# Attention and FFN kernel: item schedule reordered, context transposes double-buffered, and the routing-rank matmuls moved out of the item banks into the attention-output bank

A Trainium2 kernel in raw Bass, reviewed for correctness before it was run.

## The reference

~~~python
import numpy as np
import jax
import jax.numpy as jnp
def _softmax(x, axis=-1):
    return jax.nn.softmax(x, axis=axis)
def _gelu(x):
    return jax.nn.gelu(x, approximate=True)
def _silu(x):
    return jax.nn.silu(x)
def _sigmoid(x):
    return jax.nn.sigmoid(x)
def _layernorm(x, axis=-1, eps=1e-05):
    m = jnp.mean(x, axis=axis, keepdims=True)
    v = jnp.var(x, axis=axis, keepdims=True)
    return (x - m) / jnp.sqrt(v + eps)
def _scatter_add(tgt, idx, src, axis=0):
    return tgt.at[idx].add(src)
def _segment_sum(src, seg, n):
    return jax.ops.segment_sum(src, seg, n)
kernel_name = 'mk_xattn_ffn_d1_seqx_r4_7d5f06'
def setup_inputs(seed: int=0):
    np.random.seed(seed)
    _w = jnp.asarray
    def _rec_inputs():
        import jax
        import jax.numpy as jnp
        _rk = jax.random.key(seed)
        x = -0.0002928 + 1 * jax.random.normal(jax.random.fold_in(_rk, 1), (32, 256, 256), jnp.float32)
        _lenS = 256 - jax.random.randint(jax.random.fold_in(_rk, 7), (32,), 0, max(1, 256 // 4) + 1, jnp.int32)
        _lenS2 = 256 - jax.random.randint(jax.random.fold_in(_rk, 8), (32,), 0, max(1, 256 // 4) + 1, jnp.int32)
        _ctx_1024P = jax.random.normal(jax.random.fold_in(_rk, 11), (32, 16, 256), jnp.float32)
        _ctx_1024c = jax.random.dirichlet(jax.random.fold_in(_rk, 511), 0.3 * jnp.ones((16,), jnp.float32), (32, 256))
        _ctx_1024t = jnp.einsum('bsk,bkd->bsd', _ctx_1024c, _ctx_1024P)
        _ctx_1024t = _ctx_1024t * jax.lax.rsqrt(jnp.mean(jnp.square(_ctx_1024t)) + 1e-12) * 0.953939
        ctx_1024 = -1.39393e-06 + 0.999914 * (_ctx_1024t + 0.3 * jax.random.normal(jax.random.fold_in(_rk, 611), (32, 256, 256), jnp.float32))
        _validS = jnp.arange(256)[None, :] < _lenS[:, None]
        _validS2 = jnp.arange(256)[None, :] < _lenS2[:, None]
        _causal = jnp.tril(jnp.ones((256, 256), dtype=bool))
        mask_BxS2_bf0 = jnp.logical_not(jnp.ones((32, 256), dtype=bool))
        return (x, ctx_1024, mask_BxS2_bf0)
    x, ctx_1024, mask_BxS2_bf0 = _rec_inputs()
    def _L0_xattn_setup():
        import jax, jax.numpy as jnp
        import numpy as np
        DIM = 256
        HEADS = 16
        DIM_HEAD = 64
        INNER = HEADS * DIM_HEAD
        B, N = (2, 512)
        SCALE = DIM_HEAD ** (-0.5)
        key = jax.random.key(seed)
        ks = jax.random.split(key, 9)
        s_in = 1.0 / np.sqrt(DIM)
        s_inner = 1.0 / np.sqrt(INNER)
        return {'q': jax.random.normal(ks[0], (B, N, DIM), jnp.float32), 'k': jax.random.normal(ks[1], (B, N, DIM), jnp.float32), 'v': jax.random.normal(ks[2], (B, N, DIM), jnp.float32), 'Wq': jax.random.normal(ks[3], (DIM, INNER), jnp.float32) * s_in, 'Wk': jax.random.normal(ks[4], (DIM, INNER), jnp.float32) * s_in, 'Wv': jax.random.normal(ks[5], (DIM, INNER), jnp.float32) * s_in, 'Wo': jax.random.normal(ks[6], (INNER, DIM), jnp.float32) * s_inner, 'bo': jax.random.normal(ks[7], (DIM,), jnp.float32) * s_inner, 'mask': jnp.zeros((B, N), dtype=bool)}
    _L0_xattn_all = _L0_xattn_setup()
    _L0_xattn_in = {k: v for k, v in _L0_xattn_all.items() if k in ('Wq', 'Wk', 'Wv', 'Wo', 'bo')}
    del _L0_xattn_all
    def _L0_ffn_setup():
        import jax, jax.numpy as jnp
        import numpy as np
        B, K, D = (128, 32, 256)
        E = 32
        H = int(D * 0.25)
        def _rsqrt_uniform(key, shape, d):
            bound = d ** (-0.5)
            return jax.random.uniform(key, shape, jnp.float32, -bound, bound)
        key = jax.random.key(seed)
        ks = jax.random.split(key, 7)
        return {'x': jax.random.normal(ks[0], (B, K, D), jnp.float32), 'router_w': _rsqrt_uniform(ks[1], (E, D), D), 'router_b': _rsqrt_uniform(ks[2], (E,), D), 'weights1': _rsqrt_uniform(ks[3], (E, D, H), H), 'bias1': _rsqrt_uniform(ks[4], (E, H), H), 'weights2': _rsqrt_uniform(ks[5], (E, H, D), D), 'bias2': _rsqrt_uniform(ks[6], (E, D), D)}
    _L0_ffn_all = _L0_ffn_setup()
    _L0_ffn_in = {k: v for k, v in _L0_ffn_all.items() if k in ('router_w', 'router_b', 'weights1', 'bias1', 'weights2', 'bias2')}
    del _L0_ffn_all
    return {'x': x, 'ctx_1024': ctx_1024, 'mask_BxS2_bf0': mask_BxS2_bf0, 'L0_xattn_Wq': _L0_xattn_in['Wq'], 'L0_xattn_Wk': _L0_xattn_in['Wk'], 'L0_xattn_Wv': _L0_xattn_in['Wv'], 'L0_xattn_Wo': _L0_xattn_in['Wo'], 'L0_xattn_bo': _L0_xattn_in['bo'], 'L0_ffn_router_w': _L0_ffn_in['router_w'], 'L0_ffn_router_b': _L0_ffn_in['router_b'], 'L0_ffn_weights1': _L0_ffn_in['weights1'], 'L0_ffn_bias1': _L0_ffn_in['bias1'], 'L0_ffn_weights2': _L0_ffn_in['weights2'], 'L0_ffn_bias2': _L0_ffn_in['bias2']}
def reference(x, ctx_1024, mask_BxS2_bf0, L0_xattn_Wq, L0_xattn_Wk, L0_xattn_Wv, L0_xattn_Wo, L0_xattn_bo, L0_ffn_router_w, L0_ffn_router_b, L0_ffn_weights1, L0_ffn_bias1, L0_ffn_weights2, L0_ffn_bias2):
    import jax
    import jax.numpy as jnp
    def _L0_xattn_ref(q, k, v, Wq, Wk, Wv, Wo, bo, mask):
        import jax, jax.numpy as jnp
        import numpy as np
        DIM = 256
        HEADS = 16
        DIM_HEAD = 64
        INNER = HEADS * DIM_HEAD
        B, N = (2, 512)
        SCALE = DIM_HEAD ** (-0.5)
        b, n, _ = q.shape
        h, d = (HEADS, DIM_HEAD)
        def split_heads(x):
            return x.reshape(b, n, h, d).transpose(0, 2, 1, 3)
        qh = split_heads(q @ Wq)
        kh = split_heads(k @ Wk)
        vh = split_heads(v @ Wv)
        dots = jnp.einsum('bhid,bhjd->bhij', qh, kh) * SCALE
        mask_value = -jnp.finfo(dots.dtype).max
        dots = jnp.where(mask[:, None, None, :], mask_value, dots)
        causal = jnp.triu(jnp.ones((n, n), dtype=bool), k=1)
        dots = jnp.where(causal[None, None, :, :], mask_value, dots)
        attn = jax.nn.softmax(dots, axis=-1)
        out = jnp.einsum('bhij,bhjd->bhid', attn, vh)
        out = out.transpose(0, 2, 1, 3).reshape(b, n, h * d)
        return out @ Wo + bo
    def _L0_ffn_ref(x, router_w, router_b, weights1, bias1, weights2, bias2):
        import jax, jax.numpy as jnp
        import numpy as np
        B, K, D = (128, 32, 256)
        E = 32
        H = int(D * 0.25)
        def _rsqrt_uniform(key, shape, d):
            bound = d ** (-0.5)
            return jax.random.uniform(key, shape, jnp.float32, -bound, bound)
        b, k, d = x.shape
        x_flat = x.reshape(-1, d)
        n = x_flat.shape[0]
        logits = x_flat @ router_w.T + router_b
        routed_idx = jnp.argmax(logits, axis=-1)
        def expert_mlp(w1, b1, w2, b2):
            h = jax.nn.relu(x_flat @ w1 + b1)
            return jax.nn.relu(h @ w2 + b2)
        y_all = jax.vmap(expert_mlp)(weights1, bias1, weights2, bias2)
        out_flat = y_all[routed_idx, jnp.arange(n)]
        return out_flat.reshape(b, k, d)
    x = x + _L0_xattn_ref(_layernorm(x, axis=-1), ctx_1024, ctx_1024, L0_xattn_Wq, L0_xattn_Wk, L0_xattn_Wv, L0_xattn_Wo, L0_xattn_bo, mask_BxS2_bf0)
    x = x + _L0_ffn_ref(_layernorm(x, axis=-1), L0_ffn_router_w, L0_ffn_router_b, L0_ffn_weights1, L0_ffn_bias1, L0_ffn_weights2, L0_ffn_bias2)
    return x
_drawn_inputs = setup_inputs
def setup_inputs(seed=0):
    import zlib
    import numpy as np
    out = dict(_drawn_inputs(seed))
    spreads = {}
    factors = {'L0_ffn_bias1': 6.571}
    for name, (base, spread) in spreads.items():
        noise = np.random.default_rng([zlib.crc32(name.encode()), seed]).standard_normal(out[name].shape)
        drawn = base * np.exp(spread * noise) if base else spread * noise
        out[name] = jnp.asarray(drawn.astype(out[name].dtype))
    for name, factor in factors.items():
        out[name] = (out[name] * factor).astype(out[name].dtype)
    return out
~~~

## The kernel before

This version passed the check below.

Parts that the change does not touch are left out, as marked.

~~~python
import numpy as np
import concourse.bass as bass
import concourse.mybir as mybir
F32 = mybir.dt.float32
F32R = mybir.dt.float32r
BF16 = mybir.dt.bfloat16
I32 = mybir.dt.int32
U32 = mybir.dt.uint32
U8 = mybir.dt.uint8
ALU = mybir.AluOpType
ACT = mybir.ActivationFunctionType
AX = mybir.AxisListType
B, N, D, H, DH = 32, 256, 256, 16, 64
INNER = H * DH
E, FH = 32, 64
PAIRS = H // 2
STEPS = B * PAIRS
TOK = B * N
PAGES = (TOK - (E - 1) + 127) // 128 + (E - 1)
ROW = 260
C_MEAN, C_RSTD, C_ID, C_EXP = 256, 257, 258, 259
GRP = 5
NRT, NFW, NFX, NFO = 4, 12, 4, 8
NFH = 3
NGRP = PAGES // GRP
WCOL = 128 + 256 + 1
FLT_MAX = float(np.finfo(np.float32).max)
EPS = 1e-5
ITEMS = [("v", 2), ("v", 3), ("x2T", 0), ("xT", 0), ("cT", 0), ("lg", 0), ("v", 0), ("v", 1)]
AHEAD = 3
SLOTS = 4
NXR = 3
FIRST, LAST = -12, STEPS + 18
def items_of(i):
    row, k = i // PAIRS, i % PAIRS
    out = []
    if k == 7:
        out.append(("rk", row - 2, 0))
    if 0 <= i + AHEAD < STEPS:
        out.append(("qk", (i + AHEAD) // PAIRS, (i + AHEAD) % PAIRS))
    kind, idx = ITEMS[k]
    out.append((kind, row - 2 if kind in ("x2T", "lg") else row if kind == "v" and idx >= 2 else row + 1, idx))
    return [it for it in out if 0 <= it[1] < B]
def attention_ffn_kernel(nc, x, ctx, mask, wq, wk, wv, wo, bo, rwt, rb, fw, out):
    from contextlib import ExitStack
    x_v = x.rearrange("b (t p) d -> b p t d", p=128)
    c_v = ctx.rearrange("b (t p) d -> b p t d", p=128)
    out_v = out.rearrange("b n d -> (b n) d")
    order = [it for i in range(FIRST, LAST) for it in items_of(i)]
    seq = {it: n for n, it in enumerate(order)}
    with ExitStack() as c:
        def sb(name, shape, dt=F32):
            return c.enter_context(nc.sbuf_tensor(name, shape, dt))
        def sem(name):
            return c.enter_context(nc.semaphore(name))
        pages = nc.dram_tensor("pages", [PAGES * 128, ROW], F32, kind="Internal").ap()
        pages_g = pages.rearrange("(g p) c -> p g c", p=128)
        W = {n: (sb(n + "h", [128, 2, INNER], F32R), sb(n + "l", [128, 2, INNER], F32R)) for n in ("q", "k", "v")}
        WO = (sb("woh", [128, PAIRS, D], F32R), sb("wol", [128, PAIRS, D], F32R))
        RWT = sb("rwt", [128, 2, E])
        RB = sb("rb", [128, 2, E])
        BO = sb("bo", [128, 2, D])
        ident = sb("ident", [128, 128])
        tri = sb("tri", [128, 128], BF16)
        ones = sb("ones", [128, 128], BF16)
        iota = sb("iota", [128, E])
        iota_i = sb("iotai", [128, E], I32)
        mhalf = sb("mhalf", [128, 2])
        onesf = sb("onesf", [128, E])
        pre = sb("pre", [128, ROW])
        X = sb("x", [128, 2, 2, D])
        CT = sb("ct", [128, 2, 2, D])
        XBO = sb("xbo", [128, 2, 2, D])
        XH = sb("xh", [128, 2, D])
        XT = (sb("xth", [128, 2, 2, N], F32R), sb("xtl", [128, 2, 2, N], F32R))
        CTT = (sb("ctth", [128, 2, N], F32R), sb("cttl", [128, 2, N], F32R))
        QK = sb("qk", [128, SLOTS, 4, N], F32R)
        QK2 = sb("qk2", [128, SLOTS, 2, 2, N], F32R)
        V = sb("v", [128, 2, 2, INNER])
        PBT = sb("pbt", [128, 2, 2, 2, 386])
        PB, PT = PBT[:, 0, :, :, :], PBT[:, 1, :, :, :]
        OT = (sb("oth", [128, 2, N], F32R), sb("otl", [128, 2, N], F32R))
        MK = sb("mk", [128, 2, N], U8)
        MF = sb("mf", [128, N])
        MN = sb("mn", [128, N])
        M = sb("m", [128, 2, 384])
        DG = sb("dg", [128, 2, 128])
# ... lines 88 to 92 left out
        XR = sb("xr", [128, NXR, 2, ROW])
        XX = sb("xx", [128, 2, 2, D])
        XH2, X2T = XX[:, 0, :, :], XX[:, 1, :, :]
        LG = sb("lg", [128, 2, E])
# ... lines 97 to 99 left out
        OH = sb("oh", [128, 2, E], BF16)
        RK = sb("rk", [128, 2, E])
# ... lines 102 to 118 left out
        RT = [a.rearrange("p (g c) -> p g c", g=GRP) for a in parts(v_flat, GRP * ROW, 3) + parts(pbt_flat, GRP * ROW, 1)]
        FW = parts(pbt_flat, WCOL, 4, GRP * ROW) + parts(ct_flat, WCOL, 2) + parts(xbo_flat, WCOL, 2) + parts(xr_flat, WCOL, 4)
        FX = parts(xx_flat, D, 4)
        FXT, FHT = parts(x_flat, D, 2), parts(x_flat, 128, NFH, 2 * D)
        FO = [MF[:, :], MN[:, :], DG[:, :, :].rearrange("p j n -> p (j n)")] + parts(M[:, :, :].rearrange("p j n -> p (j n)"), D, 3) + parts(XH[:, :, :].rearrange("p t d -> p (t d)"), D, 2)
        PIECES = [("q", 0), ("k", 0), ("v", 0), ("q", 1), ("k", 1), ("v", 1), ("o", 0)]
        STG = [v_flat[:, 0:1024], v_flat[:, 1024:2048], pbt_flat[:, 0:1024], pbt_flat[:, 1024:2048], pbt_flat[:, 2048:3072],
               xx_flat[:, :], v_flat[:, 2048:4096]]
        def piece(k, part):
            n, half = PIECES[k]
            if n == "o":
                return STG[k].rearrange("p (c n) -> p c n", c=PAIRS), WO[part][:, :, :]
            return STG[k].rearrange("p (c n) -> p c n", c=2), W[n][part][:, :, half * 512:half * 512 + 512]
        PS = c.enter_context(nc.psum_tensor("ps", [128, 8, 512], F32))
        B_S, B_PT, B_O, B_WO, B_IT = 0, 2, 4, 5, 6
        l_w = [sem(f"l_w{k}") for k in range(len(PIECES))]
        l_qk = [sem(f"l_qk{j}") for j in range(SLOTS)]
        l_c = [sem(f"l_c{j}") for j in range(5)]
        l_x, l_ct, l_mk = ([sem(f"{n}{j}") for j in range(2)] for n in ("l_x", "l_ct", "l_mk"))
        l_pre = [sem(f"l_pre{j}") for j in range(NGRP)]
        p_s, p_it, p_pt, p_pv, p_wo = (sem(n) for n in ("p_s", "p_it", "p_pt", "p_pv", "p_wo"))
        a_w, a_ex, a_pt, a_oh, a_xt, a_ct, a_qk, a_v, a_x2t = (
            sem(n) for n in ("a_w", "a_ex", "a_pt", "a_oh", "a_xt", "a_ct", "a_qk", "a_v", "a_x2t"))
        (v_c, v_w, v_mx, v_rc, v_pn, v_ol, v_xt, v_ct, v_st, v_xh, v_dg, v_x2, v_s2, v_xh2, v_lg, v_oh, v_cn, v_sc, v_ad, v_t, v_ql, v_fx) = (
            sem(n) for n in ("v_c", "v_w", "v_mx", "v_rc", "v_pn", "v_ol", "v_xt", "v_ct", "v_st", "v_xh", "v_dg", "v_x2", "v_s2", "v_xh2",
                             "v_lg", "v_oh", "v_cn", "v_sc", "v_ad", "v_t", "v_ql", "v_fx"))
        g_c, g_rs, g_xb, g_m, g_r2, g_id, g_nd, g_a, g_t = (
            sem(n) for n in ("g_c", "g_rs", "g_xb", "g_m", "g_r2", "g_id", "g_nd", "g_a", "g_t"))
        g_sc = [[sem(f"g_sc{j}{t}") for t in range(2)] for j in range(NXR)]
        f_rt = [sem(f"f_rt{j}") for j in range(NRT)]
        f_w = [sem(f"f_w{j}") for j in range(NFW)]
        f_o = [sem(f"f_o{j}") for j in range(NFO)]
        fv_x, fp_t, fa_t, fp_h, fa_h, fp_y, fv_o, fv_1 = (
            sem(n) for n in ("fv_x", "fp_t", "fa_t", "fp_h", "fa_h", "fp_y", "fv_o", "fv_1"))
        def waiter(eng):
            seen = {}
            def need(s, n):
                if n > seen.get(s.name, 0):
                    seen[s.name] = n
                    eng.wait_ge(s, n)
            return need
        def evacuated(n):
            if n < 0:
                return []
            kind, b, idx = order[n]
            return {"xT": [(a_xt, b + 1), (v_xt, b + 1)], "cT": [(a_ct, b + 1), (v_ct, b + 1)],
                    "qk": [(a_qk, PAIRS * b + idx + 1), (v_ql, PAIRS * b + idx + 1)], "v": [(a_v, 4 * b + idx + 1)],
                    "x2T": [(a_x2t, b + 1)], "lg": [(v_lg, b + 1)], "rk": [(v_cn, 2 * b + 2)]}[kind]
        def bank_of(it):
            return B_IT + seq[it] % 2
        def jobs(i, k):
            b, r = divmod(i - k, PAIRS)
            return b if r == 0 and 0 <= b < B else None
        SPLITS = {-5: (0, 1), -3: (2,), -2: (3, 4), -1: (5, 6)}
        K_ST1, K_RS1, K_XH = -10, -9, -8
        K_LOAD, K_M, K_DG, K_XB = -13, -6, -4, -3
        K_X2, K_XH2, K_LG, K_PG, K_SCAN, K_ADDR = 11, 17, 21, 23, 24, 25
        block = c.enter_context(nc.Block())
        @block.sync
        def _(sp):
            need = waiter(sp)
            def load(b):
                j = b % 2
                if b >= 2:
                    need(v_xh, 2 * (b - 1))
                    need(g_xb, b - 1)
                sp.dma_start(X[:, j, :, :], x_v[b]).then_inc(l_x[j], 16)
                if b >= 2:
                    need(p_it, seq[("cT", b - 2, 0)] + 1)
                sp.dma_start(CT[:, j, :, :], c_v[b]).then_inc(l_ct[j], 16)
                if b >= 2:
                    need(g_m, 4 * (b - 1))
                sp.dma_start(MK[:, j, :], mask[b].partition_broadcast(128)).then_inc(l_mk[j], 16)
            def spread(i):
                j = i % SLOTS
                need(v_ql, i + 1)
                need(p_s, 2 * (i - SLOTS + 1))
                for h in range(2):
                    own, other = slice(64 * h, 64 * h + 64), slice(64 - 64 * h, 128 - 64 * h)
                    sp.dma_start(QK2[own, j, h, :, :].bitcast(F32), QK[own, j, 0:2, :].bitcast(F32)).then_inc(l_qk[j], 16)
                    sp.dma_start(QK2[other, j, h, :, :].bitcast(F32), QK[own, j, 0:4:3, :].bitcast(F32)).then_inc(l_qk[j], 16)
            def weights(k):
                n, half = PIECES[k]
                src = {"q": wq, "k": wk, "v": wv, "o": wo}[n].rearrange("(c p) n -> p c n", p=128)
                sp.dma_start(piece(k, 0)[0], src if n == "o" else src[:, :, half * 512:half * 512 + 512]).then_inc(l_w[k], 16)
            load(0)
            for k in range(len(PIECES)):
# ... lines 206 to 247 left out
        def _(pe):
            need = waiter(pe)
            need(g_c, 12)
            def product(dst, stat, mov, first, last):
                (sh, sl), (mh, ml) = stat, mov
                pe.matmul(dst, sh, mh, start=first, stop=False)
                pe.matmul(dst, sh, ml, start=False, stop=False)
                return pe.matmul(dst, sl, mh, start=False, stop=last)
            def item(it):
# ... lines 257 to 260 left out
                for s, v in evacuated(n - 2):
                    need(s, v)
                if kind in ("xT", "cT"):
                    if kind == "xT":
                        need(v_xh, 2 * (b + 1))
                        src = XH[:, :, :]
                    else:
                        need(l_ct[j], 16 * (b // 2 + 1))
                        src = CT[:, j, :, :]
                    for ch in range(2):
                        for t in range(2):
                            ins = pe.transpose(bank[:, ch * 256 + t * 128:ch * 256 + t * 128 + 128],
                                               src[:, t, ch * 128:ch * 128 + 128], ident[:, :])
                elif kind == "qk":
                    need(v_w, 2 if idx < 4 else 5)
                    need(v_xt, b + 1)
                    need(v_ct, b + 1)
                    for s, (w, a) in enumerate((("q", XT), ("k", CTT))):
                        for ch in range(2):
                            ins = product(bank[:, s * N:s * N + N],
                                          [t[:, ch, idx * 128:idx * 128 + 128] for t in W[w]],
                                          [t[:, j, ch, :] if w == "q" else t[:, ch, :] for t in a], ch == 0, ch == 1)
                elif kind == "v":
                    t, half = idx % 2, idx // 2
                    need(v_w, 3 if half == 0 else 6)
                    need(v_ct, b + 1)
                    for ch in range(2):
                        ins = product(bank, [a[:, ch, t * 128:t * 128 + 128] for a in CTT],
                                      [w[:, ch, half * 512:half * 512 + 512] for w in W["v"]], ch == 0, ch == 1)
                elif kind == "x2T":
                    need(v_xh2, 2 * (b + 1))
                    for ch in range(2):
                        for t in range(2):
                            ins = pe.transpose(bank[:, ch * 256 + t * 128:ch * 256 + t * 128 + 128],
                                               XH2[:, t, ch * 128:ch * 128 + 128], ident[:, :])
                elif kind == "lg":
                    need(l_c[2], 16)
                    need(a_x2t, b + 1)
                    for t in range(2):
                        for ch in range(2):
                            ins = pe.matmul(bank[:, t * E:t * E + E], X2T[:, ch, t * 128:t * 128 + 128], RWT[:, ch, :],
                                            start=ch == 0, stop=ch == 1)
                else:
                    need(v_oh, 2 * (b + 1))
                    pe.matmul(bank[:, 0:E], tri[:, :], OH[:, 0, :], start=True, stop=True)
                    pe.matmul(bank[:, E:2 * E], tri[:, :], OH[:, 1, :], start=True, stop=False)
                    pe.matmul(bank[:, E:2 * E], ones[:, :], OH[:, 0, :], start=False, stop=True)
                    pe.matmul(bank[:, 2 * E:3 * E], ones[:, :], OH[:, 0, :], start=True, stop=False)
                    ins = pe.matmul(bank[:, 2 * E:3 * E], ones[:, :], OH[:, 1, :], start=False, stop=True)
                ins.then_inc(p_it, 1)
            def scores(i):
                j = i % SLOTS
                need(l_qk[j], 64 * (i // SLOTS + 1))
                need(v_mx, 4 * i)
                for qb in range(2):
                    q, n = slice(qb * 128, qb * 128 + 128), 128 + 128 * qb
                    for h in range(2):
                        pe.matmul(PS[:, B_S + h, qb * 128:qb * 128 + n], QK2[:, j, h, 0, q], QK2[:, j, h, 1, 0:n], start=True, stop=False)
                    for h in range(2):
                        r = slice(64 * h, 64 * h + 64)
                        ins = pe.matmul(PS[:, B_S + h, qb * 128:qb * 128 + n], QK[r, j, 2, q], QK[r, j, 1, 0:n], start=False, stop=True)
                        if qb == 1:
                            ins.then_inc(p_s, 1)
            def transposes(i):
                for h in range(2):
                    need(v_pn, 4 * i + 2 * h + 2)
                    need(a_pt, 2 * (i - 1) + h + 1)
                    for k in range(3):
                        ins = pe.transpose(PS[:, B_PT + h, k * 128 + k // 2:k * 128 + k // 2 + 128],
                                           PB[:, i % 2, h, k * 128:k * 128 + 128], ident[:, :])
                    ins.then_inc(p_pt, 1)
            def values(i):
                b, p = divmod(i, PAIRS)
                j = b % 2
                need(a_oh, i)
                need(v_ol, i)
                need(a_pt, 2 * i + 2)
                need(v_c, 6)
                need(a_v, 4 * b + (2 if p < 4 else 4))
                for k in range(2):
                    for h in range(2):
                        col = (2 * p + h) * 64
                        ins = pe.matmul(PS[64 * h:64 * h + 64, B_O, 128 * k:N + 1], V[:, j, k, col:col + 64],
                                        PT[:, i % 2, h, 257 * k:257 + 129 * k], start=k == 0, stop=k == 1)
                ins.then_inc(p_pv, 1)
            def project(i):
                b, p = divmod(i, PAIRS)
                need(v_w, 7)
                need(a_oh, i + 1)
                need(v_ol, i + 1)
                if p == 0:
                    need(v_x2, b)
                for t in range(2):
                    (oh, ol), (wh, wl) = [a[:, i % 2, t * 128:t * 128 + 128] for a in OT], [w[:, p, :] for w in WO]
                    dst = PS[:, B_WO, t * D:t * D + D]
                    pe.matmul(dst, oh, wh, start=p == 0 and t == 0, stop=False, skip_group_check=True)
                    pe.matmul(dst, oh, wl, start=False, stop=False, skip_group_check=True)
                    ins = pe.matmul(dst, ol, wh, start=False, stop=p == PAIRS - 1, skip_group_check=True)
                ins.then_inc(p_wo, 1)
            for i in range(FIRST, LAST):
                its = items_of(i)
                if 0 <= i < STEPS:
                    scores(i)
                for it in its[:-1]:
                    item(it)
                if 0 <= i - 1 < STEPS:
                    transposes(i - 1)
                for it in its[-1:]:
                    item(it)
                if 0 <= i - 2 < STEPS:
                    values(i - 2)
                if 0 <= i - 3 < STEPS:
                    project(i - 3)
            def f_transposes(j):
                need(fv_x, j + 1)
                if j < 2:
                    need(v_mx, 4 * STEPS)
                need(fa_t, j - 1)
                for ch in range(2):
                    ins = pe.transpose(PS[:, j % 2, ch * 128:ch * 128 + 128], FX[j % NFX][:, ch * 128:ch * 128 + 128], ident[:, :])
                ins.then_inc(fp_t, 1)
            def f_hidden(j):
                need(fa_t, j + 1)
                need(f_w[j % NFW], 16 * (j // NFW + 1))
                need(fa_h, j - NFH + 1)
                for ch in range(2):
                    ins = pe.matmul(PS[0:FH, (2, 3, 6)[j % NFH], 0:128], FW[j % NFW][:, ch * FH:ch * FH + FH], FXT[j % 2][:, ch * 128:ch * 128 + 128],
                                    start=ch == 0, stop=ch == 1)
                ins.then_inc(fp_h, 1)
            def f_out(j):
                need(fa_h, j + 1)
                need(fv_o, j - 2)
                pe.matmul(PS[:, (4, 5, 7)[j % 3], 0:D], FHT[j % NFH][0:FH + 1, :], FW[j % NFW][0:FH + 1, 128:128 + D],
                          start=True, stop=True).then_inc(fp_y, 1)
            need(a_pt, 2 * STEPS)
            need(a_oh, STEPS)
            need(v_ol, STEPS)
            need(v_x2, B)
            need(fv_1, NFH)
# ... lines 400 to 406 left out
        @block.scalar
        def _(act):
            need = waiter(act)
            def split(k):
                need(l_w[k], 16)
                src, hi = piece(k, 0)
                act.copy(hi, src).then_inc(a_w, 1)
            def evacuate(it):
                kind, b, idx = it
                if kind in ("lg", "rk"):
                    return
                j = b % 2
                bank = PS[:, bank_of(it), :]
                need(p_it, seq[it] + 1)
                if kind == "xT":
                    act.copy(XT[0][:, j, :, :].rearrange("p c n -> p (c n)"), bank).then_inc(a_xt, 1)
                elif kind == "cT":
                    act.copy(CTT[0][:, :, :].rearrange("p c n -> p (c n)"), bank).then_inc(a_ct, 1)
                elif kind == "qk":
                    i = PAIRS * b + idx
                    need(p_s, 2 * (i - SLOTS + 1))
                    act.copy(QK[:, i % SLOTS, 0:2, :].rearrange("p s n -> p (s n)"), bank).then_inc(a_qk, 1)
                elif kind == "v":
                    need(v_w, 2 if b == 0 else 7)
                    t, half = idx % 2, idx // 2
                    act.copy(V[:, j, t, half * 512:half * 512 + 512], bank).then_inc(a_v, 1)
                else:
                    act.copy(X2T[:, :, :].rearrange("p c n -> p (c n)"), bank).then_inc(a_x2t, 1)
            for i in range(FIRST, LAST):
                its = items_of(i)
                for k in SPLITS.get(i, ()):
                    split(k)
                if 0 <= i - 3 < STEPS:
                    k = i - 3
                    need(v_fx, k + 1)
                    need(p_wo, k - 1)
                    act.copy(OT[0][:, k % 2, :], PS[:, B_O, 0:N]).then_inc(a_oh, 1)
                if 0 <= i < STEPS:
                    for h in range(2):
# ... lines 446 to 452 left out
                if 0 <= i - 1 < STEPS:
                    k = i - 1
                    for h in range(2):
                        need(p_pt, 2 * k + h + 1)
                        need(p_pv, k - 1)
                        need(v_w, 5)
                        act.copy(PT[:, k % 2, h, 0:385], PS[:, B_PT + h, 0:385]).then_inc(a_pt, 1)
                for it in its:
                    evacuate(it)
# ... lines 462 to 466 left out
            def f_xt(j):
                need(fp_t, j + 1)
                need(fp_h, j - 1)
                act.copy(FXT[j % 2], PS[:, j % 2, 0:D]).then_inc(fa_t, 1)
            need(p_it, len(order))
            need(fv_1, NFH)
# ... lines 473 to 478 left out
        def _(dve):
            need = waiter(dve)
            at = [0]
            def chain(ins):
                at[0] += 1
                ins.then_inc(v_t, 1)
                need(v_t, at[0])
            dve.memset(ones[:, :], 1.0).then_inc(v_c, 1)
            dve.memset(dg4[:, :, :], 0.0).then_inc(v_c, 1)
            dve.memset(cnt[:, :, :], 0.0).then_inc(v_c, 1)
            dve.memset(incl[:, :], 0.0).then_inc(v_c, 1)
            dve.memset(PS[:, B_PT:B_PT + 2, 256:257], 0.0).then_inc(v_c, 1)
            def split(k):
                need(a_w, k + 1)
                src, hi = piece(k, 0)
                dve.tensor_tensor(piece(k, 1)[1], src, hi.bitcast(F32), ALU.subtract).then_inc(v_w, 1)
            def qk_low(it):
                i = PAIRS * it[1] + it[2]
                need(a_qk, i + 1)
                dve.tensor_tensor(QK[:, i % SLOTS, 2:4, :].rearrange("p s n -> p (s n)"), PS[:, bank_of(it), :],
                                  QK[:, i % SLOTS, 0:2, :].rearrange("p s n -> p (s n)").bitcast(F32), ALU.subtract).then_inc(v_ql, 1)
            def low(it):
                kind, b, _i = it
                hi, lo, a, v = ([t[:, b % 2, :, :] for t in XT] + [a_xt, v_xt]) if kind == "xT" else ([t[:, :, :] for t in CTT] + [a_ct, v_ct])
                need(a, b + 1)
                dve.tensor_tensor(lo.rearrange("p c n -> p (c n)"), PS[:, bank_of(it), :],
                                  hi.rearrange("p c n -> p (c n)").bitcast(F32), ALU.subtract).then_inc(v, 1)
            def stats1(b):
                need(l_x[b % 2], 16 * (b // 2 + 1))
                need(g_rs, 2 * b)
                need(v_st, 4 * b)
                need(v_xh, 2 * b)
                for t in range(2):
                    dve.bn_stats(st1[:, t, :], X[:, b % 2, t, :]).then_inc(v_st, 1)
                for t in range(2):
                    need(v_st, 4 * b + t + 1)
                    dve.bn_aggr(mv1[:, t, :], st1[:, t, :]).then_inc(v_st, 1)
            def norm1(b):
                need(g_rs, 2 * (b + 1))
                need(v_st, 4 * (b + 1))
                if b >= 1:
                    need(p_it, seq[("xT", b - 1, 0)] + 1)
                for t in range(2):
                    dve.tensor_scalar(XH[:, t, :], X[:, b % 2, t, :], mv1[:, t, 0:1], rs1[:, t:t + 1],
                                      ALU.subtract, ALU.mult).then_inc(v_xh, 1)
            def degenerate(b):
                j = b % 2
                need(g_m, 4 * (b + 1))
                need(v_dg, 3 * b)
                need(v_fx, PAIRS * (b - 1))
                need(v_rc, 2 * PAIRS * (b - 1))
                dve.tensor_tensor_scan(DG[:, j, :], MF[:, 0:128], MF[:, 0:128], 1.0, ALU.mult, ALU.min).then_inc(v_dg, 1)
                dve.tensor_reduce(dgr[:, :], M[:, j, 0:128], AX.X, ALU.max).then_inc(v_dg, 1)
                need(v_dg, 3 * b + 2)
# ... lines 533 to 548 left out
            def normalise(i):
# ... lines 550 to 552 left out
                need(v_pn, 4 * (i - 1))
                dve.tensor_tensor(sd[:, j, :], sm[:, j, :], dg4[:, b % 2, :], ALU.add).then_inc(v_rc, 1)
                need(v_rc, 2 * i + 1)
                dve.reciprocal(rc[:, j, :], sd[:, j, :]).then_inc(v_rc, 1)
                need(v_rc, 2 * i + 2)
                for h in range(2):
                    for qb in range(2):
                        q = 2 * h + qb
                        buf = PB[:, j, h, qb * 128:128 + 256 * qb]
                        dve.tensor_scalar(buf, buf, rc[:, j, q:q + 1], None, ALU.mult).then_inc(v_pn, 1)
            def mean_rows(k):
                need(p_pv, k + 1)
                need(v_dg, 3 * (k // PAIRS + 1))
                dve.scalar_tensor_tensor(PS[:, B_O, 0:128], DG[:, k // PAIRS % 2, :], PS[:, B_O, N:N + 1], PS[:, B_O, 0:128],
                                         ALU.mult, ALU.add).then_inc(v_fx, 1)
            def o_low(k):
                need(a_oh, k + 1)
                dve.tensor_tensor(OT[1][:, k % 2, :], PS[:, B_O, 0:N], OT[0][:, k % 2, :].bitcast(F32), ALU.subtract).then_inc(v_ol, 1)
            def residual(b):
                j = b % NXR
                need(p_wo, PAIRS * (b + 1))
# ... lines 574 to 576 left out
                dve.tensor_tensor(XR[:, j, :, 0:D], PS[:, B_WO, :].rearrange("p (t d) -> p t d", t=2), XBO[:, b % 2, :, :],
                                  ALU.add).then_inc(v_x2, 1)
            def stats2(b):
                j = b % NXR
# ... lines 581 to 584 left out
                for t in range(2):
                    need(v_s2, 4 * b + t + 1)
                    dve.bn_aggr(XR[:, j, t, C_MEAN:C_RSTD + 1], st2[:, t, :]).then_inc(v_s2, 1)
            def norm2(b):
                j = b % NXR
                need(g_r2, 2 * (b + 1))
                need(v_s2, 4 * (b + 1))
                if b >= 1:
                    need(p_it, seq[("x2T", b - 1, 0)] + 1)
                for t in range(2):
                    dve.tensor_scalar(XH2[:, t, :], XR[:, j, t, 0:D], XR[:, j, t, C_MEAN:C_MEAN + 1], XR[:, j, t, C_RSTD:C_RSTD + 1],
                                      ALU.subtract, ALU.mult).then_inc(v_xh2, 1)
            def route(b):
                it = ("lg", b, 0)
                need(p_it, seq[it] + 1)
                need(l_c[3], 16)
                need(l_c[4], 16)
                dve.tensor_tensor(LG[:, :, :], PS[:, bank_of(it), 0:2 * E].rearrange("p (t e) -> p t e", t=2), RB[:, :, :],
                                  ALU.add).then_inc(v_lg, 1)
                need(v_lg, b + 1)
                need(v_ad, b)
                if b >= 1:
                    need(p_it, seq[("rk", b - 1, 0)] + 1)
                for t in range(2):
                    ins = dve.max(mx8[:, t, :], LG[:, t, :])
                    at[0] += 1
                    ins.then_inc(v_t, 1)
                need(v_t, at[0])
                for t in range(2):
                    ins = dve.max_index(ix8[:, t, :], mx8[:, t, :], LG[:, t, :])
                    at[0] += 1
                    ins.then_inc(v_t, 1)
                need(v_t, at[0])
                chain(dve.tensor_copy(ixf[:, :], ix8[:, :, 0]))
                for t in range(2):
                    dve.tensor_scalar(OH[:, t, :], iota[:, :], ixf[:, t:t + 1], None, ALU.is_equal).then_inc(v_oh, 1)
                chain(dve.tensor_copy(XR[:, b % NXR, :, C_EXP].bitcast(I32), ix8[:, :, 0]))
            def ranks(b):
                it = ("rk", b, 0)
                need(p_it, seq[it] + 1)
                need(g_a, b)
                need(v_cn, 2 * b)
                bank = PS[:, bank_of(it), :]
                old, new = cnt[:, b % 2, :], cnt[:, (b + 1) % 2, :]
                dve.tensor_tensor(RK[:, :, :], bank[:, 0:2 * E].rearrange("p (t e) -> p t e", t=2),
                                  old.unsqueeze(1).to_broadcast([128, 2, E]), ALU.add).then_inc(v_cn, 1)
                dve.tensor_tensor(new, bank[:, 2 * E:3 * E], old, ALU.add).then_inc(v_cn, 1)
                need(v_cn, 2 * b + 2)
            def scan(b):
                need(g_nd, b + 1)
                need(g_a, b)
                need(v_sc, 2 * b)
                dve.tensor_copy(pages_n[:, :], incl[:, E - 1:E]).then_inc(v_sc, 1)
                need(v_sc, 2 * b + 1)
                dve.tensor_tensor_scan(incl[:, :], onesf[:, :], need_t[:, :], pages_n[:, 0:1], ALU.mult, ALU.add).then_inc(v_sc, 1)
            def addresses(b):
                need(g_a, b + 1)
                if b >= 1:
                    for t in range(2):
                        need(g_sc[(b - 1) % NXR][t], 16 * ((b - 1) // NXR + 1))
                for t in range(2):
                    ins = dve.tensor_tensor_reduce(out=pg_s[:, t, :], in0=OH[:, t, :], in1=pg_a[:, t, :], scale=1.0, scalar=0.0,
                                                   op0=ALU.mult, op1=ALU.add, accum_out=adr[:, t:t + 1])
                    at[0] += 1
                    ins.then_inc(v_t, 1)
                need(v_t, at[0])
                dve.tensor_copy(adri[:, :], adr[:, :]).then_inc(v_ad, 1)
                need(v_ad, b + 1)
            need(g_c, 12)
            need(v_c, 5)
            EARLY = ((K_X2, residual), (K_XH, norm1), (K_XH2, norm2), (K_DG, degenerate), (K_PG, ranks), (K_SCAN, scan), (K_ADDR, addresses))
            LATE = ((K_X2, stats2), (K_ST1, stats1), (K_LG, route))
            def run_jobs(i, todo):
                for k, job in todo:
                    b = jobs(i, k)
                    if b is not None:
                        job(b)
            for i in range(FIRST, LAST):
                its = items_of(i)
                for k in SPLITS.get(i, ()):
                    split(k)
                if i == 0:
                    need(v_w, 7)
                    dve.memset(PT[:, :, :, 385:386], 1.0 / N).then_inc(v_c, 1)
                if 0 <= i - 3 < STEPS:
                    mean_rows(i - 3)
                if 0 <= i < STEPS:
                    masked(i)
                if 0 <= i - 3 < STEPS:
                    o_low(i - 3)
                run_jobs(i, EARLY)
                if 0 <= i < STEPS:
                    normalise(i)
                for it in its:
                    if it[0] == "qk":
                        qk_low(it)
                    elif it[0] in ("xT", "cT"):
                        low(it)
                run_jobs(i, LATE)
            def f_norm(j):
                g = j // GRP
# ... lines 686 to 690 left out
            def f_final(j):
                need(fp_y, j + 1)
                need(f_o[j % NFO], 16 * (j // NFO))
                dve.scalar_tensor_tensor(FO[j % NFO], PS[:, (4, 5, 7)[j % 3], 0:D], 0.0, RT[j // GRP % NRT][:, j % GRP, 0:D],
                                         ALU.max, ALU.add).then_inc(fv_o, 1)
            need(p_pv, STEPS)
            for k in range(NFH):
# ... lines 698 to 704 left out
        def _(gp):
# ... lines 706 to 734 left out
            def x_bias(b):
# ... lines 736 to 738 left out
                need(v_x2, b - 1)
                gp.tensor_tensor(XBO[:, b % 2, :, :], X[:, b % 2, :, :], BO[:, :, :], ALU.add).then_inc(g_xb, 1)
            def mask_tile(b):
                j = b % 2
# ... lines 743 to 746 left out
                need(g_m, 4 * b + 1)
                gp.tensor_scalar(MN[:, :], MF[:, :], -FLT_MAX, None, ALU.mult).then_inc(g_m, 1)
                need(g_m, 4 * b + 2)
                gp.affine_select(M[:, j, 0:128], MN[:, 0:128], [[-1, 128]], ALU.is_ge, -FLT_MAX, base=0,
# ... lines 751 to 754 left out
            def rstd2(b):
                j = b % NXR
                need(v_s2, 4 * (b + 1))
                gp.tensor_scalar(ve2[:, :], XR[:, j, :, C_RSTD], EPS, None, ALU.add).then_inc(g_r2, 1)
                need(g_r2, 2 * b + 1)
                gp.tensor_tensor(XR[:, j, :, C_RSTD], ve2[:, :], mhalf[:, :], ALU.pow).then_inc(g_r2, 1)
                gp.iota(XR[:, j, :, C_ID].bitcast(I32), [[128, 2]], base=N * b, channel_multiplier=1).then_inc(g_id, 1)
            def new_pages(b):
# ... lines 763 to 766 left out
                chain(gp.tensor_scalar(pg_n2[:, :], pg_d[:, :], 128.0, None, ALU.is_gt))
                gp.tensor_tensor(need_t[:, :], pg_n1[:, :], pg_n2[:, :], ALU.add).then_inc(g_nd, 1)
                need(g_nd, b + 1)
            def two(a):
                return a[:, :].unsqueeze(1).to_broadcast([128, 2, E])
            def place(b):
# ... lines 773 to 781 left out
                need(v_ad, b)
                gp.tensor_tensor(pg_a[:, :, :], pg_a0[:, :, :], pg_gd[:, :, :], ALU.add).then_inc(g_a, 1)
                need(g_a, b + 1)
                chain(gp.tensor_tensor(pg_nD[:, :], pg_n1[:, :], pg_D[:, :], ALU.mult))
# ... lines 786 to 788 left out
            def dispatch(b):
# ... lines 790 to 793 left out
                for t in range(2):
                    gp.indirect_dma_start(pages[:, :], bass.IndirectOffsetOnAxis(adri[:, t:t + 1], 0), XR[:, b % NXR, t, :], None,
                                          bounds_check=PAGES * 128 - 1, oob_is_err=False).then_inc(g_sc[b % NXR][t], 16)
            for i in range(FIRST, LAST):
                for k, job in ((K_RS1, rstd1), (K_M, mask_tile), (K_XB, x_bias), (K_X2, rstd2), (K_PG, new_pages),
# ... lines 799 to 802 left out
            for j in range(PAGES):
                need(fv_o, j + 1)
                gp.indirect_dma_start(out_v, bass.IndirectOffsetOnAxis(RT[j // GRP % NRT][:, j % GRP, C_ID:C_ID + 1].bitcast(I32), 0), FO[j % NFO], None,
                                      bounds_check=TOK - 1, oob_is_err=False).then_inc(f_o[j % NFO], 16)
_OUTS = [((B, N, D), "float32")]
def kernel(x, ctx_1024, mask_BxS2_bf0, L0_xattn_Wq, L0_xattn_Wk, L0_xattn_Wv, L0_xattn_Wo, L0_xattn_bo, L0_ffn_router_w,
# ... lines 809 to 823 left out
    for name, a in given.items():
        a = _np.ascontiguousarray(a)
        arrays[f"in_{name}_dram"] = a
        args.append(nc.dram_tensor(f"in_{name}_dram", a.shape, _mybir.dt.from_np(a.dtype), kind="ExternalInput").ap())
    for i, (shape, dtype) in enumerate(_OUTS):
        args.append(nc.dram_tensor(f"out_{i}_dram", shape, _mybir.dt.from_np(_np.dtype(dtype)), kind="ExternalOutput").ap())
# ... lines 830 to 833 left out
~~~

## The change

The change takes the rank product out of the rotating item banks, so that each row issues a regular 16 items, and puts it in the free columns of the attention-output bank with its own semaphore `p_rk`. The x and context transposes move one step earlier, which requires two buffers for `CTT`; the second-norm transpose moves two steps later, with `K_XH2` following it. The vector engine reads the ranks at the head of its step, between one pair's value product and the next, so the shared bank is never in use by two engines.

~~~diff
--- before.py
+++ after.py
@@ -25,18 +25,16 @@
 NGRP = PAGES // GRP
 WCOL = 128 + 256 + 1
 FLT_MAX = float(np.finfo(np.float32).max)
 EPS = 1e-5
-ITEMS = [("v", 2), ("v", 3), ("x2T", 0), ("xT", 0), ("cT", 0), ("lg", 0), ("v", 0), ("v", 1)]
+ITEMS = [("v", 2), ("v", 3), ("xT", 0), ("cT", 0), ("x2T", 0), ("lg", 0), ("v", 0), ("v", 1)]
 AHEAD = 3
 SLOTS = 4
 NXR = 3
 FIRST, LAST = -12, STEPS + 18
 def items_of(i):
     row, k = i // PAIRS, i % PAIRS
     out = []
-    if k == 7:
-        out.append(("rk", row - 2, 0))
     if 0 <= i + AHEAD < STEPS:
         out.append(("qk", (i + AHEAD) // PAIRS, (i + AHEAD) % PAIRS))
     kind, idx = ITEMS[k]
     out.append((kind, row - 2 if kind in ("x2T", "lg") else row if kind == "v" and idx >= 2 else row + 1, idx))
@@ -72,9 +70,9 @@
         CT = sb("ct", [128, 2, 2, D])
         XBO = sb("xbo", [128, 2, 2, D])
         XH = sb("xh", [128, 2, D])
         XT = (sb("xth", [128, 2, 2, N], F32R), sb("xtl", [128, 2, 2, N], F32R))
-        CTT = (sb("ctth", [128, 2, N], F32R), sb("cttl", [128, 2, N], F32R))
+        CTT = (sb("ctth", [128, 2, 2, N], F32R), sb("cttl", [128, 2, 2, N], F32R))
         QK = sb("qk", [128, SLOTS, 4, N], F32R)
         QK2 = sb("qk2", [128, SLOTS, 2, 2, N], F32R)
         V = sb("v", [128, 2, 2, INNER])
         PBT = sb("pbt", [128, 2, 2, 2, 386])
@@ -130,14 +128,15 @@
                 return STG[k].rearrange("p (c n) -> p c n", c=PAIRS), WO[part][:, :, :]
             return STG[k].rearrange("p (c n) -> p c n", c=2), W[n][part][:, :, half * 512:half * 512 + 512]
         PS = c.enter_context(nc.psum_tensor("ps", [128, 8, 512], F32))
         B_S, B_PT, B_O, B_WO, B_IT = 0, 2, 4, 5, 6
+        RKP = PS[:, B_O, 320:320 + 3 * E]
         l_w = [sem(f"l_w{k}") for k in range(len(PIECES))]
         l_qk = [sem(f"l_qk{j}") for j in range(SLOTS)]
         l_c = [sem(f"l_c{j}") for j in range(5)]
         l_x, l_ct, l_mk = ([sem(f"{n}{j}") for j in range(2)] for n in ("l_x", "l_ct", "l_mk"))
         l_pre = [sem(f"l_pre{j}") for j in range(NGRP)]
-        p_s, p_it, p_pt, p_pv, p_wo = (sem(n) for n in ("p_s", "p_it", "p_pt", "p_pv", "p_wo"))
+        p_s, p_it, p_pt, p_pv, p_wo, p_rk = (sem(n) for n in ("p_s", "p_it", "p_pt", "p_pv", "p_wo", "p_rk"))
         a_w, a_ex, a_pt, a_oh, a_xt, a_ct, a_qk, a_v, a_x2t = (
             sem(n) for n in ("a_w", "a_ex", "a_pt", "a_oh", "a_xt", "a_ct", "a_qk", "a_v", "a_x2t"))
         (v_c, v_w, v_mx, v_rc, v_pn, v_ol, v_xt, v_ct, v_st, v_xh, v_dg, v_x2, v_s2, v_xh2, v_lg, v_oh, v_cn, v_sc, v_ad, v_t, v_ql, v_fx) = (
             sem(n) for n in ("v_c", "v_w", "v_mx", "v_rc", "v_pn", "v_ol", "v_xt", "v_ct", "v_st", "v_xh", "v_dg", "v_x2", "v_s2", "v_xh2",
@@ -162,18 +161,18 @@
                 return []
             kind, b, idx = order[n]
             return {"xT": [(a_xt, b + 1), (v_xt, b + 1)], "cT": [(a_ct, b + 1), (v_ct, b + 1)],
                     "qk": [(a_qk, PAIRS * b + idx + 1), (v_ql, PAIRS * b + idx + 1)], "v": [(a_v, 4 * b + idx + 1)],
-                    "x2T": [(a_x2t, b + 1)], "lg": [(v_lg, b + 1)], "rk": [(v_cn, 2 * b + 2)]}[kind]
+                    "x2T": [(a_x2t, b + 1)], "lg": [(v_lg, b + 1)]}[kind]
         def bank_of(it):
             return B_IT + seq[it] % 2
         def jobs(i, k):
             b, r = divmod(i - k, PAIRS)
             return b if r == 0 and 0 <= b < B else None
         SPLITS = {-5: (0, 1), -3: (2,), -2: (3, 4), -1: (5, 6)}
         K_ST1, K_RS1, K_XH = -10, -9, -8
         K_LOAD, K_M, K_DG, K_XB = -13, -6, -4, -3
-        K_X2, K_XH2, K_LG, K_PG, K_SCAN, K_ADDR = 11, 17, 21, 23, 24, 25
+        K_X2, K_XH2, K_LG, K_RK, K_PG, K_SCAN, K_ADDR = 11, 19, 21, 22, 23, 24, 25
         block = c.enter_context(nc.Block())
         @block.sync
         def _(sp):
             need = waiter(sp)
@@ -278,15 +277,15 @@
                     for s, (w, a) in enumerate((("q", XT), ("k", CTT))):
                         for ch in range(2):
                             ins = product(bank[:, s * N:s * N + N],
                                           [t[:, ch, idx * 128:idx * 128 + 128] for t in W[w]],
-                                          [t[:, j, ch, :] if w == "q" else t[:, ch, :] for t in a], ch == 0, ch == 1)
+                                          [t[:, j, ch, :] for t in a], ch == 0, ch == 1)
                 elif kind == "v":
                     t, half = idx % 2, idx // 2
                     need(v_w, 3 if half == 0 else 6)
                     need(v_ct, b + 1)
                     for ch in range(2):
-                        ins = product(bank, [a[:, ch, t * 128:t * 128 + 128] for a in CTT],
+                        ins = product(bank, [a[:, j, ch, t * 128:t * 128 + 128] for a in CTT],
                                       [w[:, ch, half * 512:half * 512 + 512] for w in W["v"]], ch == 0, ch == 1)
                 elif kind == "x2T":
                     need(v_xh2, 2 * (b + 1))
                     for ch in range(2):
@@ -299,15 +298,8 @@
                     for t in range(2):
                         for ch in range(2):
                             ins = pe.matmul(bank[:, t * E:t * E + E], X2T[:, ch, t * 128:t * 128 + 128], RWT[:, ch, :],
                                             start=ch == 0, stop=ch == 1)
-                else:
-                    need(v_oh, 2 * (b + 1))
-                    pe.matmul(bank[:, 0:E], tri[:, :], OH[:, 0, :], start=True, stop=True)
-                    pe.matmul(bank[:, E:2 * E], tri[:, :], OH[:, 1, :], start=True, stop=False)
-                    pe.matmul(bank[:, E:2 * E], ones[:, :], OH[:, 0, :], start=False, stop=True)
-                    pe.matmul(bank[:, 2 * E:3 * E], ones[:, :], OH[:, 0, :], start=True, stop=False)
-                    ins = pe.matmul(bank[:, 2 * E:3 * E], ones[:, :], OH[:, 1, :], start=False, stop=True)
                 ins.then_inc(p_it, 1)
             def scores(i):
                 j = i % SLOTS
                 need(l_qk[j], 64 * (i // SLOTS + 1))
@@ -328,13 +320,24 @@
                     for k in range(3):
                         ins = pe.transpose(PS[:, B_PT + h, k * 128 + k // 2:k * 128 + k // 2 + 128],
                                            PB[:, i % 2, h, k * 128:k * 128 + 128], ident[:, :])
                     ins.then_inc(p_pt, 1)
+            def ranks_of(b):
+                i = min(PAIRS * b + K_RK - 2, STEPS)
+                need(v_oh, 2 * (b + 1))
+                need(a_oh, i)
+                need(v_ol, i)
+                pe.matmul(RKP[:, 0:E], tri[:, :], OH[:, 0, :], start=True, stop=True)
+                pe.matmul(RKP[:, E:2 * E], tri[:, :], OH[:, 1, :], start=True, stop=False)
+                pe.matmul(RKP[:, E:2 * E], ones[:, :], OH[:, 0, :], start=False, stop=True)
+                pe.matmul(RKP[:, 2 * E:3 * E], ones[:, :], OH[:, 0, :], start=True, stop=False)
+                pe.matmul(RKP[:, 2 * E:3 * E], ones[:, :], OH[:, 1, :], start=False, stop=True).then_inc(p_rk, 1)
             def values(i):
                 b, p = divmod(i, PAIRS)
                 j = b % 2
                 need(a_oh, i)
                 need(v_ol, i)
+                need(v_cn, 2 * ((i + 1 - K_RK) // PAIRS + 1))
                 need(a_pt, 2 * i + 2)
                 need(v_c, 6)
                 need(a_v, 4 * b + (2 if p < 4 else 4))
                 for k in range(2):
@@ -366,8 +369,11 @@
                 if 0 <= i - 1 < STEPS:
                     transposes(i - 1)
                 for it in its[-1:]:
                     item(it)
+                b = jobs(i, K_RK)
+                if b is not None:
+                    ranks_of(b)
                 if 0 <= i - 2 < STEPS:
                     values(i - 2)
                 if 0 <= i - 3 < STEPS:
                     project(i - 3)
@@ -412,17 +418,17 @@
                 src, hi = piece(k, 0)
                 act.copy(hi, src).then_inc(a_w, 1)
             def evacuate(it):
                 kind, b, idx = it
-                if kind in ("lg", "rk"):
+                if kind == "lg":
                     return
                 j = b % 2
                 bank = PS[:, bank_of(it), :]
                 need(p_it, seq[it] + 1)
                 if kind == "xT":
                     act.copy(XT[0][:, j, :, :].rearrange("p c n -> p (c n)"), bank).then_inc(a_xt, 1)
                 elif kind == "cT":
-                    act.copy(CTT[0][:, :, :].rearrange("p c n -> p (c n)"), bank).then_inc(a_ct, 1)
+                    act.copy(CTT[0][:, j, :, :].rearrange("p c n -> p (c n)"), bank).then_inc(a_ct, 1)
                 elif kind == "qk":
                     i = PAIRS * b + idx
                     need(p_s, 2 * (i - SLOTS + 1))
                     act.copy(QK[:, i % SLOTS, 0:2, :].rearrange("p s n -> p (s n)"), bank).then_inc(a_qk, 1)
@@ -498,9 +504,9 @@
                 dve.tensor_tensor(QK[:, i % SLOTS, 2:4, :].rearrange("p s n -> p (s n)"), PS[:, bank_of(it), :],
                                   QK[:, i % SLOTS, 0:2, :].rearrange("p s n -> p (s n)").bitcast(F32), ALU.subtract).then_inc(v_ql, 1)
             def low(it):
                 kind, b, _i = it
-                hi, lo, a, v = ([t[:, b % 2, :, :] for t in XT] + [a_xt, v_xt]) if kind == "xT" else ([t[:, :, :] for t in CTT] + [a_ct, v_ct])
+                hi, lo, a, v = [t[:, b % 2, :, :] for t in (XT if kind == "xT" else CTT)] + ([a_xt, v_xt] if kind == "xT" else [a_ct, v_ct])
                 need(a, b + 1)
                 dve.tensor_tensor(lo.rearrange("p c n -> p (c n)"), PS[:, bank_of(it), :],
                                   hi.rearrange("p c n -> p (c n)").bitcast(F32), ALU.subtract).then_inc(v, 1)
             def stats1(b):
@@ -602,10 +608,9 @@
                 dve.tensor_tensor(LG[:, :, :], PS[:, bank_of(it), 0:2 * E].rearrange("p (t e) -> p t e", t=2), RB[:, :, :],
                                   ALU.add).then_inc(v_lg, 1)
                 need(v_lg, b + 1)
                 need(v_ad, b)
-                if b >= 1:
-                    need(p_it, seq[("rk", b - 1, 0)] + 1)
+                need(p_rk, b)
                 for t in range(2):
                     ins = dve.max(mx8[:, t, :], LG[:, t, :])
                     at[0] += 1
                     ins.then_inc(v_t, 1)
@@ -619,17 +624,16 @@
                 for t in range(2):
                     dve.tensor_scalar(OH[:, t, :], iota[:, :], ixf[:, t:t + 1], None, ALU.is_equal).then_inc(v_oh, 1)
                 chain(dve.tensor_copy(XR[:, b % NXR, :, C_EXP].bitcast(I32), ix8[:, :, 0]))
             def ranks(b):
-                it = ("rk", b, 0)
-                need(p_it, seq[it] + 1)
+                need(p_rk, b + 1)
+                need(p_pv, min(PAIRS * b + K_RK - 1, STEPS))
                 need(g_a, b)
                 need(v_cn, 2 * b)
-                bank = PS[:, bank_of(it), :]
                 old, new = cnt[:, b % 2, :], cnt[:, (b + 1) % 2, :]
-                dve.tensor_tensor(RK[:, :, :], bank[:, 0:2 * E].rearrange("p (t e) -> p t e", t=2),
+                dve.tensor_tensor(RK[:, :, :], RKP[:, 0:2 * E].rearrange("p (t e) -> p t e", t=2),
                                   old.unsqueeze(1).to_broadcast([128, 2, E]), ALU.add).then_inc(v_cn, 1)
-                dve.tensor_tensor(new, bank[:, 2 * E:3 * E], old, ALU.add).then_inc(v_cn, 1)
+                dve.tensor_tensor(new, RKP[:, 2 * E:3 * E], old, ALU.add).then_inc(v_cn, 1)
                 need(v_cn, 2 * b + 2)
             def scan(b):
                 need(g_nd, b + 1)
                 need(g_a, b)
@@ -651,9 +655,9 @@
                 dve.tensor_copy(adri[:, :], adr[:, :]).then_inc(v_ad, 1)
                 need(v_ad, b + 1)
             need(g_c, 12)
             need(v_c, 5)
-            EARLY = ((K_X2, residual), (K_XH, norm1), (K_XH2, norm2), (K_DG, degenerate), (K_PG, ranks), (K_SCAN, scan), (K_ADDR, addresses))
+            EARLY = ((K_X2, residual), (K_XH, norm1), (K_XH2, norm2), (K_DG, degenerate), (K_SCAN, scan), (K_ADDR, addresses))
             LATE = ((K_X2, stats2), (K_ST1, stats1), (K_LG, route))
             def run_jobs(i, todo):
                 for k, job in todo:
                     b = jobs(i, k)
@@ -665,8 +669,9 @@
                     split(k)
                 if i == 0:
                     need(v_w, 7)
                     dve.memset(PT[:, :, :, 385:386], 1.0 / N).then_inc(v_c, 1)
+                run_jobs(i, ((K_PG, ranks),))
                 if 0 <= i - 3 < STEPS:
                     mean_rows(i - 3)
                 if 0 <= i < STEPS:
                     masked(i)
~~~

## The check

The check is the build for the chip, then a run in the instruction-level simulator with its race detector on. The run must end, and the outputs must be finite and agree with the reference within bounds. The ways it can end:

A. it passes
B. a data race: two accesses to the same memory (SBUF, PSUM or DRAM) that nothing orders, a PSUM bank conflict among them
C. a semaphore race: a wait that different increments can meet, or an increment or clear that is not ordered with a wait and can change what the wait sees
D. deadlock or hang: instructions wait on each other for ever, whether the build finds the cycle, the simulator stops, or the run times out
E. NaN or inf turns up in an output or on the way
F. wrong values: finite, but they differ from the reference by more than the check allows
G. a read of memory that was never written or still holds another tile's data, or an access out of bounds
H. the build refuses the kernel: no space, an operand or instruction that the hardware rules do not allow, or a check of the builder such as low-precision accumulation
I. the chip stops the program with an error

## The review, before the run

**Bank 4 (`B_O`), now shared; least trusted.** `RKP` is columns 320–415. The attention output uses 0–256, so the data is disjoint and inside one bank. The engines still have to be kept apart.

- PE runs `ranks_of(b)` at step 8b+22, just before `values(8b+20)`. It waits for `a_oh` and `v_ol` ≥ 8b+20, so the ScalarE copy and `o_low` of pair 8b+19 have finished. `mean_rows` of that pair precedes the copy through `v_fx`.
- The previous rank read is also done. `v_oh` ≥ 2(b+1) comes from `route(b)`, which follows `ranks(b-1)` on VectorE, and that job ends with its own `v_cn` wait.
- `ranks(b)` runs at step 8b+23 after `p_rk` ≥ b+1 and `p_pv` ≥ 8b+21, so `values(8b+20)` is complete.
- `values(8b+21)` waits for `v_cn` ≥ 2·((8b+21+1−22)//8+1) = 2(b+1), so PE cannot write during the read. For `values(8b+20)` the formula gives 2b, which avoids a circular wait.
- The ScalarE copy of pair 8b+20 needs `v_fx` ≥ 8b+21. `mean_rows(8b+20)` supplies that, and it follows `ranks(b)` in VectorE order. No two engines meet in the bank.

**Written bits.** Each `start=True` clears bits over the whole bank in the quadrants it writes, as the Trainium skill's PSUM page states, but leaves the data. The rank groups are closed before `values` starts, and `values` runs both its k halves with no rank matmul between them. Finished ranks therefore survive the later start. The earlier `rk` item and `scores` already relied on finished columns surviving a later start in the bank.

**Ends of the loop.** For i < 21 the `v_cn` target is zero or negative, so there is no wait. At i = 255 it is 60, and 64 are produced. For b = 30 and 31 the clamp gives 256, which `a_oh`, `v_ol` and `p_pv` all reach. `ranks(31)` falls at step 271 and `addresses(31)` at 273, inside `LAST` = 274.

**Deadlock.** `ranks(b)` needs PE step 8b+22. That step needs `route(b)` from VectorE step 8b+21, `o_low(8b+19)` from VectorE step 8b+22, and ScalarE steps up to 8b+22. Nothing there needs VectorE step 8b+23. `g_a` ≥ b comes from the previous row's placement.

**`CTT`.** `cT(b)` is now at 8b−5, while `qk(b−1,7)` still reads the previous row at 8b−4, so two buffers are necessary. Both readers, `qk` and `v`, use `[:, j, ch, …]`, and both writers use `b % 2`. Buffer b%2 is overwritten by `cT(b+2)` at 8b+11, after its last reader at 8b+4. The `p_it` wait on the in-order PE carries that ordering to ScalarE, and `a_ct` carries it to VectorE.

**Other moved items.**
- `xT(b)` at 8b−6 follows `norm1(b)` at 8b−8.
- `norm2(b)` at 8b+19 precedes `x2T(b)` at 8b+20 and `lg(b)` at 8b+21.
- `XR[b%3]` is rewritten only at 8b+35.
- `XH2` and `X2T` reuse is still covered by `p_it`.

**Item banks.** The parity changes, but `bank_of` and `evacuated(n - 2)` both follow `seq`. Every remaining kind lists all its readers. `len(order)` still equals the total of `p_it`.

**`OH`, `RK`, `cnt`.** `route` waits for `p_rk` ≥ b and `v_ad` ≥ b before it rewrites `OH`. `RK` and `cnt` keep their `g_a` and `v_cn` waits.

**FFN phase.** `f_out` reuses bank 4. PE waits for `fv_1`, which VectorE raises after its main loop and so after `ranks(31)`.

**Resources.** `CTT` adds 4 KiB per partition. The listed tensors come to about 180 KiB plus small ones, within the roughly 208 KiB on the SBUF page. There is one more semaphore, about 125 in all. `RKP` slices as `bank` did.

**Numerics.** The matmuls and their order within each sum are unchanged.

**Remaining doubt.** Some unchanged lines are not shown. `values` also closes its group on a narrower column range than it opened, and a strict group check could object to a different start in that bank; the successive `values` calls that passed make this unlikely.

Chances: A 87%, B 4%, C 1%, D 3%, E 0.5%, F 1.5%, G 1%, H 1.5%, I 0.5%.

Forecast: A

## The result

The version passed the check.

## An earlier try

An earlier version of this change failed with a data race:

~~~text
PsumBankConflict: PSUM bank conflict (core 0): DVE READ(ps) and the earlier PE WRITE(ps) both use PSUM bank 4, partitions 0-31, and nothing orders them: the earlier instruction is PE instruction #948 and engine DVE is only synchronized with PE instructions through #945. Two engines may not access one 2048-byte PSUM bank within the same 32-partition quadrant at the same time, reads included and whether or not their bytes overlap (here partitions 0-63 on PE and 0-127 on DVE): the bank is one single-ported RAM per partition and the hardware does not arbitrate. On trn2 the NEFF runs to completion and NRT reports TRAINIUM_NC_ERROR_TYPE_PSUM_COLLISION (NRT_EXEC_COMPLETED_WITH_ERR, code 1004), a colliding read can return corrupted data and a colliding Activation or DVE write is mostly dropped; measured for every pairing of a PE write, an Activation read or write and a DVE read or write in one block, clean across quadrants and across banks. Order the two with a semaphore wait, or put them on different banks. (neuron-cc's scheduler fences such pairs, in a pass concourse does not run; Tile serializes the accesses to each PSUM bank.)
[cut]
~~~

From that version to this one:

~~~diff
--- before.py
+++ after.py
@@ -620,18 +620,19 @@
                     at[0] += 1
                     ins.then_inc(v_t, 1)
                 need(v_t, at[0])
                 chain(dve.tensor_copy(ixf[:, :], ix8[:, :, 0]))
                 for t in range(2):
                     dve.tensor_scalar(OH[:, t, :], iota[:, :], ixf[:, t:t + 1], None, ALU.is_equal).then_inc(v_oh, 1)
                 chain(dve.tensor_copy(XR[:, b % NXR, :, C_EXP].bitcast(I32), ix8[:, :, 0]))
             def ranks(b):
                 need(p_rk, b + 1)
+                need(p_pv, min(PAIRS * b + K_RK - 1, STEPS))
                 need(g_a, b)
                 need(v_cn, 2 * b)
                 old, new = cnt[:, b % 2, :], cnt[:, (b + 1) % 2, :]
                 dve.tensor_tensor(RK[:, :, :], RKP[:, 0:2 * E].rearrange("p (t e) -> p t e", t=2),
                                   old.unsqueeze(1).to_broadcast([128, 2, E]), ALU.add).then_inc(v_cn, 1)
                 dve.tensor_tensor(new, RKP[:, 2 * E:3 * E], old, ALU.add).then_inc(v_cn, 1)
                 need(v_cn, 2 * b + 2)
             def scan(b):
                 need(g_nd, b + 1)
~~~

## Which parts matter

Each of these was run through the same check:

- the change without its part at lines 332 to 370 (from `def values(i):`) of the kernel before: deadlocked ("DeadlockException: Deadlock detected! / simulate(): machine quiescent with 9 timeline(s) still parked — deadlock: /   core 0 I-18439: parked on SemWait { wait: SyncWait { sync_type: semaphore, id: 177, ant_name: Some("v_fx"), wait_mode: sem_ge_imm, wait_value: Some(21), wait_reg: None }, receive_overhead_ns: 4 }")

## Why

**Rank read against the next value product, bank 4.** PE issues `ranks_of(b)` at step 8b+22 and `values(8b+20)` directly after it. VectorE reads `RKP` at the head of step 8b+23. The wait on `p_rk` covers the rank matmuls only, so the read could overlap the value matmuls that follow them. The earlier try differed only in lacking one line, and it failed there. The tool named a DVE read and a PE write in bank 4 with "partitions 0-63 on PE and 0-127 on DVE". The first head's value matmul writes exactly `PS[64 * h:64 * h + 64, B_O, ...]` with h = 0.

The added line is `need(p_pv, min(PAIRS * b + K_RK - 1, STEPS))`. It asks for 8b+21, the count that `values(8b+20)` brings `p_pv` to. `mean_rows(8b+20)`, next on VectorE, waits for the same count. Disjoint columns were no protection, because the conflict is per bank and quadrant.

**The other direction.** `values(8b+21)` must not start while VectorE reads. `need(v_cn, 2 * ((i + 1 - K_RK) // PAIRS + 1))` gives 2(b+1) for that pair and only 2b for pair 8b+20. The ordering has a second source: `values(8b+21)` also needs `v_ol` ≥ 8b+21. `o_low(8b+20)` gives that, after `ranks(b)` on VectorE. Demanding 2(b+1) one pair earlier would make `values(8b+20)` wait for `ranks(b)`, which waits for that same product: a deadlock (not run).

**Rank matmuls against readers of the previous pair.** `ranks_of` waits for `a_oh` and `v_ol` up to 8b+20. These cover the ScalarE copy and the `o_low` of pair 8b+19. The clamp to `STEPS` matters for b = 30 and 31: unclamped, they would ask for 260 and 268, while only 256 increments come (not run).

**The part left out.** Its range holds both the `v_cn` wait in `values` and the call of `ranks_of`. Without the call, `p_rk` stays 0. In code order, VectorE enters `ranks(0)` at step 23 before `mean_rows(20)` and stops at `need(p_rk, b + 1)`. `v_fx` then stays at 20. ScalarE at step 23 handles k = 20 and needs 21, which is the printed park on `v_fx` with value 21. So the missing call accounts for the deadlock; the run says nothing about the `v_cn` wait alone.

**Written bits.** Each `start=True` clears bits over the bank in the quadrants it writes and keeps the data. No start falls between the halves of a rank sum. In `values` the start for the second head falls between the k = 0 and k = 1 products of the first, but it writes the other partition half, so it leaves the first head's bits alone. The finished ranks therefore survive the start of `values(8b+20)`. On a chip, a rank matmul with `start=True` placed between the two k halves would make the second overwrite instead of add (not run).

**`CTT`.** `cT(b)` now runs at step 8b−5, while `qk(b−1, 7)` reads the previous row at 8b−4. With one buffer, ScalarE would overwrite what PE still reads (not run). With two, buffer b % 2 is rewritten by `cT(b+2)` at 8b+11, after its last reader `qk(b, 7)` at 8b+4. The `p_it` wait carries that order.

**Moved items.** `norm2` at 8b+19 precedes `x2T` at 8b+20 and `lg` at 8b+21. `bank_of` and `evacuated` follow `seq`, so the changed parity corrects itself.

**Not settled.** No run isolates the `a_oh`/`v_ol` waits in `ranks_of`, the clamps or the second `CTT` buffer. The hand-over of bank 4 from `ranks(31)` to `f_out` rests on `fv_1` and `fv_x`, whose increments are among the lines left out.

## On a chip

No chip run is shown. `p_rk` is raised only by the last of the five rank matmuls, which is sound on a chip because matmuls complete in program order, as the Trainium skill's TensorE page says. That finished ranks survive a later `start=True` in the same bank rests on the skill's PSUM page, which reports that only the written bits are cleared.

## The review in hindsight

The review was right. The deciding step was working out `p_pv` ≥ 8b+21 and seeing that it means `values(8b+20)` is complete before VectorE reads `RKP`. The earlier try failed for want of exactly that wait.

It also placed `ranks(b)` before `mean_rows(8b+20)` in VectorE order, which agrees with the `v_fx` value of 21 in the deadlock of the reduced version. It evaluated the `v_cn` formula for both neighbouring pairs and so ruled out the circular wait.

One addition: the review names the `v_cn` wait as what keeps `values(8b+21)` away from the read, which is right. The existing wait on `v_ol` ≥ 8b+21 also orders it, since `o_low(8b+20)` follows `ranks(b)`. This does not affect the forecast. The remaining doubt about a strict group check is closed by the passing run.

## What to carry to other kernels

When a result moves into the free columns of a PSUM bank that another product uses, list every access of both users in engine order and close each neighbouring pair of different engines with a semaphore count. A wait on the producer of the data is not enough: the same engine's next write to that bank must also be finished or held back, as the earlier try showed. Then check that the two waits do not point at each other, and that every count is still reached at the end of the loop. A consumer put ahead of other work in an in-order engine also holds up that work if its producer is missing, so the printed park may name a different semaphore.
